# A change to a kernel

A Trainium2 kernel in raw Bass. Each change is traced through the code before it is run; then its result is given, and at the end why.

## The inputs

The reference program's inputs, by name, type and shape:

~~~text
x: float32 [64, 64, 256]
cond_1024: float32 [64, 256]
L0_cond_Wx: float32 [256, 1024]
L0_cond_Wh: float32 [256, 1024]
L0_cond_b: float32 [1024]
L0_ffn_w_gate: float32 [768, 256]
L0_ffn_w_up: float32 [768, 256]
L0_ffn_w_down: float32 [256, 768]
L1_cond_Wx: float32 [256, 256]
L1_cond_Wh: float32 [256, 256]
L1_cond_b: float32 [256]
L1_ffn_router_w: float32 [256, 8]
L1_ffn_router_b: float32 [8]
L1_ffn_sw1: float32 [256, 512]
L1_ffn_sb1: float32 [512]
L1_ffn_sw2: float32 [512, 256]
L1_ffn_sb2: float32 [256]
L1_ffn_rw1: float32 [8, 256, 512]
L1_ffn_rb1: float32 [8, 512]
L1_ffn_rw2: float32 [8, 512, 256]
L1_ffn_rb2: float32 [8, 256]
~~~

## The kernel

This version passes the check below. Parts that the changes do not touch are left out, as marked.

~~~python
from contextlib import ExitStack
import concourse.bass as bass
from concourse import mybir
ALU = mybir.AluOpType
ACT = mybir.ActivationFunctionType
AX = mybir.AxisListType
F32 = mybir.dt.float32
F16 = mybir.dt.float16
I16 = mybir.dt.int16
U16 = mybir.dt.uint16
I32 = mybir.dt.int32
U32 = mybir.dt.uint32
ds = bass.ds
P = 128
N = 64
T = 64
D = 256
KD = D // P
SC = KD * N
TILES = T // 2
GATES = 4 * D
I0 = 768
IT = I0 // P
# ... lines 24 to 28 left out
SUPER_T = T // SUPERS
CH = 4
PAIRS = TILES // 2
NEXT = ((0, 1), (2, 3), (4,), (5,))
BLOCK = 1024
BLOCKS = CH * IT
WBLK = 32
PIECES = 3 * I0 // P
QMAX = 32767.0
TINY = 1e-12
WS = 256.0
BIAS_SLOTS0 = GATES // P
# ... lines 41 to 49 stand in the diff
UROWS = HALVES * P
UNITS = T * N * TOP_K // UROWS + E - 1
DUMMY = E - 1
ROW = 2 * D + 2 * (SLOTS + 1)
W_AT = D
# ... lines 55 to 59 left out
K_DST, K_LANE, K_BASE, K_UNIT = 0, TILES, TILES + HALVES, TILES + HALVES + E
K_TRASH = K_UNIT + UNITS
K_COLS = K_TRASH + RING * HALVES
def mixed_layers(nc, a, rows_dram, out):
    with ExitStack() as ctx:
        def sb(name, shape, dt):
            return ctx.enter_context(nc.sbuf_tensor(name, shape, dt))
        def sem(name):
            return ctx.enter_context(nc.semaphore(name))
        ps = ctx.enter_context(nc.psum_tensor("ps", [P, 8, 512], F32))
        big = sb("big", [P, BLOCKS * BLOCK], F32)
        big16 = big[:, :].bitcast(F16)
        xn = sb("xn", [P, TILES, D], F32)
        xh = sb("xh", [P, T * SC], F16)
        xl = sb("xl", [P, T * SC], F16)
        xh_v = xh[:, :].rearrange("p (k t n) -> p k t n", k=KD, n=N)
        xl_v = xl[:, :].rearrange("p (k t n) -> p k t n", k=KD, n=N)
        wt_h = sb("wt_h", [P, PIECES, D], F16)
        wt_l = sb("wt_l", [P, PIECES, D], F16)
# ... lines 79 to 102 left out
        maxes = sb("maxes", [P, 4, 64], F32)
# ... lines 104 to 106 left out
        blk_s = sb("blk_s", [P, 3, 16], F32)
        mrow = sb("mrow", [P, 16], F32)
        before = sb("before", [P, E, E], F32)
# ... lines 110 to 134 left out
        wn = part(4096, PIECES * D).rearrange("p (q c) -> p q c", c=D)
# ... lines 136 to 145 left out
        wd = part(15488, 512)
        w16 = part(16000, 256).bitcast(I16)
        hs = part(16384, T * SC)
# ... lines 149 to 155 left out
        xs = tmp[:, 1024:2048].bitcast(F16).rearrange("p (s h d) -> p s h d", s=XRING, h=2)
        xt = tmp[:, 2048:3072].bitcast(F16).rearrange("p (s h k c) -> p s h k c", s=XRING, h=2, k=KD)
        stage = tmp[:, 0:2048].rearrange("p (m c) -> p m c", m=2)
        hf = [tmp[:, 2048 + 512 * i:2560 + 512 * i] for i in range(2)]
        EXP = 4096
        H1_AT = SLOTS * EXP
        def h1(part_, ht):
            at = H1_AT + part_ * 2048 + ht * 512
            return big16[:, at:at + 512]
        rows = wt_h[:, :, :].rearrange("p q c -> p (q c)")[:, 0:4 * ROW].rearrange("p (t c) -> p t c", c=ROW)
        empty = wt_l[:, :, :].rearrange("p q c -> p (q c)")[:, 0:ROW]
        rows32 = wt_h[:, :, :].rearrange("p q c -> p (q c)")[:, 0:4 * ROW].bitcast(F32).rearrange(
            "p (t c) -> p t c", c=ROW // 2)
        empty32 = empty.bitcast(F32)
        spare = wt_l[:, :, :].rearrange("p q c -> p (q c)").bitcast(F32)[:, 512:]
# ... lines 171 to 177 left out
        lg, zz, ee, rank = (spare[:, at:at + 4 * E].rearrange("p (t e) -> p t e", e=E) for at in range(384, 512, 4 * E))
# ... lines 179 to 181 left out
                for u in range(RING)]
        XT = 2 * KD * UROWS
        xrt = [xl[:, u * XT:(u + 1) * XT] for u in range(RING)]
        H = HT * UROWS
        h1r = [xl[:, RING * XT + 2 * u * H:RING * XT + 2 * (u + 1) * H] for u in range(2)]
# ... lines 187 to 195 stand in the diff
        prep_v = sem("prep_v")
        h_hi = sem("h_hi")
        h_lo = sem("h_lo")
        w0_hi = sem("w0_hi")
        f_done, ig_done, o_done = sem("f_done"), sem("ig_done"), sem("o_done")
# ... lines 201 to 207 stand in the diff
        wq_step = sem("wq_step")
        w_tr, wt_hi_done, wt_lo_done = sem("w_tr"), sem("wt_hi_done"), sem("wt_lo_done")
        m_col, m_row, m_top, m_all, m_step = (sem(s) for s in ("m_col", "m_row", "m_top", "m_all", "m_step"))
        xq_int, xq_hi, xq_lo = sem("xq_int"), sem("xq_hi"), sem("xq_lo")
        pair_done, pair_free_v, pair_free_a = sem("pair_done"), sem("pair_free_v"), sem("pair_free_a")
        gate_max = sem("gate_max")
        gate_q, gate_t, gate_s, gated, gated_max = (
            sem(s) for s in ("gate_q", "gate_t", "gate_s", "gated", "gated_max"))
        up_q, gated_q, prod, prod_max = sem("up_q"), sem("gated_q"), sem("prod"), sem("prod_max")
        o_int, o_hi, o_lo = sem("o_int"), sem("o_hi"), sem("o_lo")
        down, x2_new, x2_hi, x2_lo, x2_tr, x2_out = (
            sem(s) for s in ("down", "x2_new", "x2_hi", "x2_lo", "x2_tr", "x2_out"))
        e_hi, e_lo = sem("e_hi"), sem("e_lo")
        b1_tr, b1_ready = sem("b1_tr"), sem("b1_ready")
        r_sum, r_tanh, r_hi, r_lo = sem("r_sum"), sem("r_tanh"), sem("r_hi"), sem("r_lo")
        d_const, empty_made, d_rows = sem("d_const"), sem("empty_made"), sem("d_rows")
        d_fill = [sem(f"d_fill{e}") for e in range(E)]
        placed_sum, row_ps, row_copied, row_tail, row_idx, filled = (
            sem(s) for s in ("placed_sum", "row_ps", "row_copied", "row_tail", "row_idx", "filled"))
        table, rows_go, result_go = sem("table"), sem("rows_go"), sem("result_go")
        u_load = [sem(f"u_load{i}") for i in range(RING)]
        u_turned = [sem(f"u_turned{i}") for i in range(RING)]
        u_out = [sem(f"u_out{i}") for i in range(RING)]
        u_up, u_gelu, u_hi, u_lo, u_down, u_y, u_dst = (
            sem(s) for s in ("u_up", "u_gelu", "u_hi", "u_lo", "u_down", "u_y", "u_dst"))
        up1, gelu, split_lo, down1, added = (
            sem(s) for s in ("up1", "gelu", "split_lo", "down1", "added"))
        route, route_step, route_z, route_e, w9_done, w9_tr, w9t_done, route_c, carried = (
            sem(s) for s in ("route", "route_step", "route_z", "route_e", "w9_done", "w9_tr", "w9t_done", "route_c", "carried"))
# ... lines 237 to 247 left out
        def w0_parts():
            for hi, lo, raw, scale in ((wx_h, wx_l, wx_raw, WS), (wh_h, wh_l, wh_raw, WS / 2)):
                hv, lv, rv = (v.rearrange("p (k c) -> p k c", k=KD) for v in (hi, lo, raw))
# ... lines 251 to 253 left out
        out_rows = out[0:T * N, :].rearrange("(n j tt) d -> tt n j d", tt=2, n=N)
        block = ctx.enter_context(nc.Block())
        @block.sync
        def _(sp):
            sp.dma_start(cond_n[:, :], a["cond_1024"]).then_inc(d_cond, 16)
            def load_x(i):
                j0, j1 = X_CHUNKS[i:i + 2]
                for tt in range(2):
                    sp.dma_start(xn[tt * N:(tt + 1) * N, j0:j1, :],
                                 x_dram.rearrange("n (j tt) d -> tt n j d", tt=2)[tt, :, j0:j1, :]).then_inc(d_x[i], 16)
            load_x(0)
            for dst, name, done in ((wx_raw, "L0_cond_Wx", d_wx), (wh_raw, "L0_cond_Wh", d_wh)):
# ... lines 266 to 295 stand in the diff
                             a[name].rearrange("(k p) c -> p k c", p=P)).then_inc(d_rnn, 16)
            sp.dma_start(wr_raw[:, :].rearrange("p (k c) -> p k c", k=KD),
                         a["L1_ffn_router_w"].rearrange("(k p) c -> p k c", p=P)).then_inc(d_rnn, 16)
            sp.dma_start(rb_all[:, :], a["L1_ffn_router_b"].rearrange("(a e) -> a e", a=1).broadcast_to([P, E])).then_inc(d_rnn, 16)
            sp.dma_start(consts[:, :], a["consts"]).then_inc(d_const, 16)
            sp.dma_start(b1_n[0:E * HT, :], a["L1_ffn_rb1"].rearrange("e (h c) -> (e h) c", c=P)).then_inc(d_moe_small, 16)
            sp.dma_start(b1_n[E * HT:SLOTS * HT, :], a["L1_ffn_sb1"].rearrange("(h c) -> h c", c=P)).then_inc(d_moe_small, 16)
            for g in range(0, 3 * SLOTS, SLOTS):
                sp.dma_start(b2_raw[g:g + E, :], a["L1_ffn_rb2"]).then_inc(d_moe_small, 16)
                sp.dma_start(b2_raw[g + E:g + SLOTS, :], a["L1_ffn_sb2"].rearrange("(a c) -> a c", a=1)
                             ).then_inc(d_moe_small, 16)
# ... lines 307 to 310 left out
            def store_base(s):
                sp.wait_ge(added, 2 * s + 3)
                for tt in range(2):
                    sp.dma_start(out_rows[tt, :, 4 * s:4 * s + 4, :],
                                 xn[tt * N:(tt + 1) * N, 4 * s:4 * s + 4, :]).then_inc(d_base, 16)
            sp.wait_ge(o_lo, BLOCKS)
            for q in range(SLOTS):
# ... lines 318 to 320 left out
                for m, (dst, src) in enumerate(((st1, s1), (st2, s2))):
                    if q:
                        sp.wait_ge(e_lo, 2 * q + m - 1)
                    sp.dma_start(dst, src).then_inc(d_stage[m], 16)
# ... lines 325 to 328 left out
            sp.wait_ge(d_rows, 16 * (TOP_K * TILES + 1))
            sp.wait_ge(table, TABLE_STEPS)
            def load(i, u):
                tile = sp.value_load(unit_i[0:1, 1, ds(i, 1)], min_val=0, max_val=E * REGION // UROWS + DUMMY - 1)
                sp.dma_start_transpose(xrt[u].bitcast(I16).rearrange("p (q r) -> p q r", r=UROWS),
                                       rows_dram.rearrange("(a r) c -> a r c", r=UROWS)[
                                           ds(tile, 1), :, 0:2 * D].rearrange("a r c -> (a r) c")).then_inc(u_turned[u], 16)
                sp.dma_start(xr[u][:, :, 2 * D:ROW].bitcast(I16),
                             rows_dram.rearrange("(a h p) c -> p a h c", h=HALVES, p=P)[
                                 :, ds(tile, 1), :, 2 * D:ROW].rearrange("p a h c -> p (a h) c")).then_inc(u_load[u], 16)
            def refill(g, u):
                sp.wait_ge(u_dst, RING * g + u - RING + 1)
                load(RING * g + u, u)
            for i in range(E):
                sp.wait_ge(d_fill[i], 16 * HALVES)
# ... lines 344 to 347 left out
            with sp.Fori(E // RING, TURNS - 1) as g:
# ... lines 349 to 353 left out
        def _(pool):
# ... lines 355 to 357 left out
                n += 1
                ins.then_inc(const_step, 1)
                pool.wait_ge(const_step, n)
            step(pool.memset(ident[:, :], 0.0))
            step(pool.affine_select(out=ident[:, :], in_=ident[:, :], compare_op=ALU.not_equal, fill=1.0,
# ... lines 363 to 378 stand in the diff
            step(pool.tensor_copy(ident16[:, :], ident[:, :]))
            step(pool.memset(ones16[:, :], 1.0))
            step(pool.memset(tri16[:, :], 1.0))
# ... lines 382 to 391 stand in the diff
            pool.memset(empty32[:, DST_AT:DST_AT + 1], NOWHERE).then_inc(empty_made, 1)
            pool.wait_ge(empty_made, 2)
            pool.dma_start(rows_dram.rearrange("(a p) c -> p a c", p=P)[:, E * REGION // P:, :],
                           empty.bitcast(I16).unsqueeze(1).broadcast_to([P, DUMMY * HALVES, ROW])).then_inc(d_rows, 16)
            def to_rows(src, index, done):
# ... lines 397 to 412 left out
            with pool.Fori(0, SUPERS - 1) as s:
# ... lines 414 to 417 left out
            def results(g, count):
                for u in range(count):
# ... lines 420 to 422 left out
                    first = pool.value_load(unit_i[0:1, 2, ds(i, 1)], min_val=0, max_val=UNITS)
# ... lines 424 to 426 left out
                    for h in range(HALVES):
                        at = HALVES * u + h
# ... lines 429 to 432 left out
            for u in range(RING):
                pool.dma_start(out[T * N + u * UROWS:T * N + (u + 1) * UROWS, :].rearrange("(h p) d -> p h d", p=P),
                               empty32[:, 0:D].unsqueeze(1).broadcast_to([P, HALVES, D])).then_inc(u_out[u], OUT0)
            pool.wait_ge(table, TABLE_STEPS)
            pool.wait_ge(d_base, 16 * 2 * SUPERS)
# ... lines 438 to 443 left out
        def _(pe):
            pe.wait_ge(const_step, 3)
            pe.wait_ge(d_cond, 16)
# ... lines 447 to 449 left out
            def gate_ps(par, s):
                bank, at = (0, s) if s < 2 else (2, s - 2) if s < 6 else (4, s - 6)
# ... lines 452 to 457 left out
            def x_part(slot, par, half):
                for s in range(4 * half, 4 * half + 4):
                    g = GATE_ORDER[s]
                    for k in range(KD):
                        cols = slice(k * GATES + g * P, k * GATES + (g + 1) * P)
                        for w, h in ((wx_h, 0), (wx_l, 0), (wx_h, 1)):
                            mm = pe.matmul(gate_ps(par, s), w[:, cols], xt[:, slot, h, k, :], start=False, stop=False,
                                           skip_group_check=True)
                if half:
                    mm.then_inc(x_used, 1)
# ... lines 468 to 486 left out
            def lstm_turn(i, pieces, last):
                for r in range(STEPS):
                    q, u = r // 2, r % 2
                    h_part(STEPS * i + r, u, q % 2)
                    if not (last and q == XRING - 1):
                        n = (q + 1) % XRING
                        if u == 0:
# ... lines 494 to 501 stand in the diff
            pe.wait_ge(prep_v, PREP_X)
            biases(1)
            biases(0)
            pe.wait_ge(x_turned[0], 16)
# ... lines 506 to 517 stand in the diff
                pe.wait_ge(m_top, n + 1)
                pe.matmul(ps[:, 7, 256 + n:257 + n], ones_row[:, :], top[:, n:n + 1],
                          start=True, stop=True).then_inc(m_all, 1)
            def ffn_pass(first_piece, free, before_=None, maxima=(), chunk_ready=None):
                def chunk(cc, first):
                    if chunk_ready is not None:
                        pe.wait_ge(chunk_ready, 2 * cc + 2)
                    for it in range(IT):
                        pe.wait_ge(free[0], free[1] + 1 + IT * cc + it)
# ... lines 527 to 529 left out
                        for half in range(2):
                            o = ps[:, 2 * (it % 3) + half, :]
                            r = [v[:, :, ds(16 * cc + 8 * half, 8), :] for v in (xh_v, xl_v)]
                            n = 0
                            for k in range(KD):
                                for w, x in ((wt_h, 0), (wt_l, 0), (wt_h, 1)):
# ... lines 536 to 543 left out
                with pe.Fori(1, CH) as cc:
                    chunk(cc, False)
            spread(0)
            pe.wait_ge(wt_lo_done, PIECES // 2)
            ffn_pass(0, (pair_free_a, 0), chunk_ready=xq_lo)
            ffn_pass(IT, (pair_free_v, 0), pair_free_a, maxima=(1,))
            ffn_pass(IT, (pair_free_a, BLOCKS), pair_free_v, maxima=(2, 3))
            spread(4)
            def down_products(cc, j, it):
                pieces = slice(2 * IT + it // 2, 2 * IT + it // 2 + I0 // D + 1, I0 // D)
                cols = slice((it % 2) * P, (it % 2 + 1) * P)
                for h in range(2):
                    for w, x in ((wt_h, 0), (wt_l, 0), (wt_h, 1)):
                        at = (IT * cc + it) * 2 * BLOCK + x * BLOCK + (2 * j + h) * P
# ... lines 558 to 561 left out
            def x2_transpose(n, j, first):
# ... lines 563 to 565 left out
                for part_, v in enumerate((x2h[j], x2l[j])):
                    for k in range(KD):
                        for h in range(2):
                            at = part_ * 512 + k * 2 * P + h * P
# ... lines 570 to 572 left out
            def down_turn(cc, first):
                for j in range(4):
                    n = 4 * cc + j
                    pe.wait_ge(x2_new, n - 3)
                    for it in range(IT):
                        if j == 0:
                            pe.wait_ge(o_lo, IT * cc + it + 1)
# ... lines 580 to 593 left out
            pe.wait_ge(d_moe_small, 16 * 8)
            pe.transpose(ps[:, 7, 0:SLOTS * HT], b1_n[:, :], ident[0:SLOTS * HT, 0:SLOTS * HT]).then_inc(b1_tr, 1)
            pe.wait_ge(x2_out, SUPER_T // 4)
            def rnn_step(t, first=False):
# ... lines 598 to 609 left out
                def at(v, when):
# ... lines 611 to 627 left out
            def superchunk(c, with_rnn):
# ... lines 629 to 645 left out
                for ht in range(HT):
# ... lines 647 to 650 left out
                    for k in range(KD):
                        for low, x in ((0, 0), (1, 0), (0, 1)):
                            at = E * EXP + low * 1024 + k * H1 + ht * P
                            mm = pe.matmul(ps[:, ht, :], big16[:, at:at + P], rhs[x][:, k, :, :], start=n == 0, stop=n == 5)
                            n += 1
                            if ht == 0:
                                for _ in range(4):
                                    last = next(routing)
                    if ht == 0:
                        last.then_inc(route, 1)
# ... lines 661 to 672 left out
                for b in range(2):
                    for t2 in range(2):
                        for part_, v in enumerate((xh, xl)):
                            for k in range(KD):
                                at = t2 * 512 + part_ * D + k * P
# ... lines 678 to 681 left out
                def down(tt):
                    n = 0
                    for ht in range(HT):
                        for hp, wp in ((0, 0), (0, 1), (1, 0)):
                            at = E * EXP + 2048 + wp * 1024 + ht * D
# ... lines 687 to 729 left out
            def unit_up(i, g, u, e):
                pe.wait_ge(u_turned[u], 16 * g + 16)
                for ht in range(HT):
# ... lines 733 to 735 left out
                    for k in range(KD):
                        for low, x in ((0, 0), (1, 0), (0, 1)):
                            at = (x * KD + k) * UROWS
# ... lines 739 to 745 left out
            def unit_down(i, u, e):
# ... lines 747 to 750 left out
                for ht in range(HT):
                    for hp, wp in ((0, 0), (0, 1), (1, 0)):
                        for h in range(HALVES):
                            at = hp * H + ht * UROWS + h * P
# ... lines 755 to 760 left out
            def units(g, last):
                now = expert(RING * g)
                count = LAST if last else RING
                for u in range(count):
                    i = RING * g + u
                    if not (last and u + 1 >= count):
# ... lines 767 to 771 left out
            with pe.Fori(1, TURNS - 1) as g:
# ... lines 773 to 775 left out
        def _(act):
            b0 = a["L0_cond_b"].rearrange("(g c) -> g c", c=P)
            b1 = a["L1_cond_b"].rearrange("(g c) -> g c", c=P)
            for half in range(2):
                at = half * BIAS_SLOTS0
                act.dma_start(braw0[at:at + 2, :], b0[2:4, :]).then_inc(d_b, 16)
                act.dma_start(braw0[at + 2:at + 4, :], b0[0:2, :]).then_inc(d_b, 16)
                act.dma_start(braw0[at + 4:at + 6, :], b0[6:8, :]).then_inc(d_b, 16)
                act.dma_start(braw0[at + 6:at + 8, :], b0[4:6, :]).then_inc(d_b, 16)
                at = half * BIAS_SLOTS1
                act.dma_start(braw1[at:at + BIAS_SLOTS1, :], b1).then_inc(d_b, 16)
# ... lines 787 to 791 left out
            def lstm_step(t, u, par):
                act.wait_ge(f_done, t + 1)
                act.activation(gc[:, 0:SC].rearrange("p (g n) -> p g n", n=N), of_step(0, par, u, 2 * P), ACT.Tanh,
                               scale=1 / WS).then_inc(f_tanh, 1)
                act.wait_ge(ig_done, t + 1)
                act.activation(gc[:, SC:3 * SC].rearrange("p (g n) -> p g n", n=N), of_step(2, par, u, 4 * P), ACT.Tanh,
                               scale=1 / WS).then_inc(ig_tanh, 1)
                act.wait_ge(o_done, t + 1)
                act.activation(og.rearrange("p (g n) -> p g n", n=N), of_step(4, par, u, 2 * P), ACT.Tanh,
# ... lines 801 to 806 stand in the diff
                for r in range(STEPS):
                    q = r // 2
                    lstm_step(STEPS * i + r, r % 2, q % 2)
                    if r % 2 == 0 and not (last and q == XRING - 1):
                        preset((q + 1) % 2, 4, 6, 8, o_preset)
# ... lines 812 to 822 stand in the diff
                    act.wait_ge(d_wh, 16)
                act.activation(hi, raw, ACT.Copy, scale=scale).then_inc(w0_hi, 1)
            act.wait_ge(bias_ps, 1)
            for bank, s0, s1 in ((0, 0, 2), (2, 2, 6), (4, 6, 8)):
# ... lines 827 to 838 stand in the diff
                    act.wait_ge(xq_lo, c - 1)
                act.activation(qb[c % 2], hs[:, c * BLOCK:(c + 1) * BLOCK], ACT.Copy, scale=col(C_IH)).then_inc(xq_int, 1)
            def pair(it):
                return ps[:, 2 * (it % 3):2 * (it % 3) + 2, :].rearrange("p b c -> p (b c)")
            def blk(p):
                return big[:, ds(p * BLOCK, BLOCK)]
# ... lines 845 to 847 left out
            with act.Fori(0, CH) as cc:
                for it in range(IT):
                    act.wait_ge(pair_done, IT * cc + it + 1)
                    act.activation(blk(IT * cc + it), pair(it), ACT.Copy, scale=col(C_U)).then_inc(pair_free_a, 1)
            act.wait_ge(m_step, 9)
            act.wait_ge(pair_free_a, 3 + BLOCKS)
            with act.Fori(0, CH) as cc:
                for it in range(IT):
                    p = IT * cc + it
                    act.wait_ge(gated, p + 1)
                    act.activation(qb[it % 2], blk(p), ACT.Copy, scale=col(C_IG)).then_inc(gate_q, 1)
# ... lines 859 to 863 left out
                    act.activation(sq[it % 2], blk(p), ACT.Copy, bias=32768.0, scale=32768.0).then_inc(gate_s, 1)
            act.wait_ge(m_step, 18)
            with act.Fori(0, CH) as cc:
                for it in range(IT):
                    p = IT * cc + it
                    act.wait_ge(pair_done, 2 * BLOCKS + p + 1)
                    act.wait_ge(prod, p + 1)
                    act.activation(qb[it % 2], pair(it), ACT.Copy, scale=col(C_FU)).then_inc(pair_free_a, 1)
                    act.activation(tmp_i[:, (2 + it % 2) * BLOCK:(3 + it % 2) * BLOCK], blk(p), ACT.Copy,
                                   scale=col(C_F2)).then_inc(gated_q, 1)
            act.wait_ge(m_step, 23)
            def o_integers(p, it, first):
                if not first:
                    act.wait_ge(o_lo, p - 1)
                act.activation(qb[it % 2], blk(p), ACT.Copy, scale=col(C_F3)).then_inc(o_int, 1)
            def x2_high(n, j, first):
# ... lines 880 to 882 left out
                act.activation(x2h[j], xn[:, ds(2 * n, 2), :].rearrange("p t c -> p (t c)"), ACT.Copy).then_inc(x2_hi, 1)
# ... lines 884 to 906 left out
            act.activation(b1_t[:, :], ps[:, 7, 0:SLOTS * HT], ACT.Copy).then_inc(b1_ready, 1)
            act.wait_ge(b1_ready, 1)
            def rnn_tanh(t):
                act.wait_ge(r_sum, t + 1)
                act.activation(hr[:, :], ps[:, 6, 0:SC], ACT.Tanh, scale=1 / WS).then_inc(r_tanh, 1)
            def expert_high(q, e, m):
                act.wait_ge(d_stage[m], 16 * q + 16)
                act.activation(big16[:, ds(e * EXP + m * 2048, 1024)], stage[:, m, :], ACT.Copy,
                               scale=WS).then_inc(e_hi, 1)
# ... lines 916 to 922 left out
            def superchunk(c, with_rnn):
# ... lines 924 to 929 left out
                def rows_out(b):
                    act.wait_ge(row_ps, 2 * c + b + 1)
                    act.wait_ge(d_rows, 16 + 128 * c)
                    act.activation(rows[:, 2 * b:2 * b + 2, 0:2 * D],
                                   ps[:, b, :].bitcast(F16).rearrange("p (t c) -> p t c", t=2),
                                   ACT.Copy).then_inc(row_copied, 1)
# ... lines 936 to 991 left out
        def _(dve):
# ... lines 993 to 1003 left out
            def split(hi, lo, src, scale):
                prep(dve.tensor_scalar(hi, src, scale, None, ALU.mult))
                dve.wait_ge(prep_v, n_prep)
                prep(dve.scalar_tensor_tensor(out=lo, in0=src, scalar=scale, in1=hi, op0=ALU.mult, op1=ALU.subtract))
            prep(dve.memset(cell, 0.0))
            dve.wait_ge(const_step, 2)
            def selector(sel, neg, slots, width, scales):
                low, high = ident[0:2 * slots, 0:slots], ident[0:2 * slots, slots:2 * slots]
                v = sel[:, :].rearrange("q (s n) -> q s n", n=width)
                prep(dve.tensor_tensor(v, low.unsqueeze(2).broadcast_to([2 * slots, slots, width]),
                                       high.unsqueeze(2).broadcast_to([2 * slots, slots, width]), ALU.add))
                prep(dve.tensor_reduce(neg[:, :], high, AX.X, ALU.add))
# ... lines 1016 to 1018 left out
                    prep(dve.tensor_scalar(sel[:, s0 * width:s1 * width], sel[:, s0 * width:s1 * width], f, None, ALU.mult))
            selector(sel0, nlow0, BIAS_SLOTS0, P, ((0, 4, WS / 2), (4, 6, WS), (6, 8, WS / 2)))
            selector(sel1, nlow1, BIAS_SLOTS1, N, ((0, BIAS_SLOTS1, WS),))
            dve.wait_ge(cond_t, 1)
            c0 = ps[:, 6, 0:SC]
            dve.tensor_scalar(hb[:, 0, 0, :], c0, 2.0, None, ALU.mult).then_inc(h_hi, 1)
# ... lines 1025 to 1031 stand in the diff
                prep(dve.scalar_tensor_tensor(out=br[:, :], in0=bh[:, :], scalar=neg[:, 0:1], in1=raw[:, :],
                                              op0=ALU.mult, op1=ALU.add))
            for i, (hi, lo, raw, scale) in enumerate(w0_parts()):
                dve.wait_ge(w0_hi, i + 1)
                prep(dve.scalar_tensor_tensor(out=lo, in0=raw, scalar=scale, in1=hi, op0=ALU.mult, op1=ALU.subtract))
                if i == 1:
                    dve.wait_ge(d_b, 16 * 10)
                    dve.wait_ge(prep_v, 10)
                    bias(bhi0, brow0, braw0, nlow0)
# ... lines 1041 to 1054 stand in the diff
                dve.wait_ge(c_tanh, t + 1)
                dve.wait_ge(o_tanh, t + 1)
                hi, h = hb[:, 1 - u, 0, :], hs[:, ds(t * SC, SC)]
                dve.scalar_tensor_tensor(out=hi, in0=og, scalar=1.0, in1=tc,
                                         op0=ALU.add, op1=ALU.mult).then_inc(h_hi, 1)
                dve.scalar_tensor_tensor(out=h, in0=og, scalar=1.0, in1=tc,
                                         op0=ALU.add, op1=ALU.mult).then_inc(hs_done, 1)
# ... lines 1062 to 1105 stand in the diff
                dve.tensor_reduce(top[:, n:n + 1], ps[0:1, 7, 0:P], AX.X, ALU.max).then_inc(m_top, 1)
                dve.wait_ge(m_all, n + 1)
                return ps[:, 7, 256 + n:257 + n]
            n_step = 0
            def mstep(ins):
                nonlocal n_step
# ... lines 1112 to 1119 stand in the diff
            mstep(dve.memset(col(C_R), 0.0))
            assert n_step == 4
            for c in range(8):
                dve.wait_ge(xq_int, c + 1)
                hi, lo = (v[:, :, 8 * c:8 * c + 8, :].rearrange("p k t n -> p t k n") for v in (xh_v, xl_v))
# ... lines 1125 to 1127 left out
                dve.tensor_tensor(lo, q, hi, ALU.subtract).then_inc(xq_lo, 1)
            dve.wait_ge(d_rnn, 64)
            split(rx_h[:, :], rx_l[:, :], rx_raw, WS)
            split(rh_h[:, :], rh_l[:, :], rh_raw, WS)
            split(wr_h[:, :], wr_l[:, :], wr_raw[:, :], WS)
            assert n_prep == PREP1
            dve.wait_ge(d_moe_small, 16 * 8)
            prep(dve.tensor_copy(b2_hi[:, :], b2_raw[:, :]))
            prep(dve.tensor_reduce(nlow2[:, :], ident[0:3 * SLOTS, 2 * SLOTS:3 * SLOTS], AX.X, ALU.add))
# ... lines 1137 to 1141 left out
            prep(dve.memset(w9[:, :, E:SLOTS], 1 / WS))
            def pair(it):
                return ps[:, 2 * (it % 3):2 * (it % 3) + 2, :].rearrange("p b c -> p (b c)")
            def blk(p):
                return big[:, ds(p * BLOCK, BLOCK)]
            def abs_max(out_, in_):
                return dve.tensor_reduce(out_, in_, AX.X, ALU.max, apply_absolute_value=True)
            with dve.Fori(0, CH) as cc:
                for it in range(IT):
                    dve.wait_ge(pair_free_a, 3 + IT * cc + it + 1)
                    abs_max(maxes[:, 1, ds(IT * cc + it, 1)], blk(IT * cc + it)).then_inc(gate_max, 1)
# ... lines 1153 to 1160 left out
            with dve.Fori(0, CH) as cc:
                for it in range(IT):
                    p = IT * cc + it
                    dve.wait_ge(pair_done, BLOCKS + p + 1)
                    abs_max(maxes[:, 2, ds(p, 1)], pair(it)).then_inc(pair_free_v, 1)
# ... lines 1166 to 1168 left out
                    abs_max(maxes[:, 3, ds(p, 1)], blk(p)).then_inc(gated_max, 1)
# ... lines 1170 to 1183 left out
            with dve.Fori(0, CH) as cc:
                for it in range(IT):
# ... lines 1186 to 1191 left out
                    abs_max(maxes[:, 1, ds(p, 1)], blk(p)).then_inc(prod_max, 1)
# ... lines 1193 to 1200 left out
            def o_split(p, it):
# ... lines 1202 to 1206 left out
                dve.tensor_tensor(lo, qb[it % 2], hi, ALU.subtract).then_inc(o_lo, 1)
            def down_turn(cc, first, last):
                for j in range(4):
# ... lines 1210 to 1215 left out
                    dve.tensor_tensor(x2l[j], tiles, x2h[j], ALU.subtract).then_inc(x2_lo, 1)
# ... lines 1217 to 1225 left out
            def rnn_split(t):
# ... lines 1227 to 1231 left out
                dve.tensor_tensor(lo, new, hi, ALU.subtract).then_inc(r_lo, 1)
            def expert_low(q, e, m):
                dve.wait_ge(e_hi, 2 * q + m + 1)
                at = e * EXP + m * 2048
                dve.scalar_tensor_tensor(out=big16[:, ds(at + 1024, 1024)], in0=stage[:, m, :], scalar=WS,
                                         in1=big16[:, ds(at, 1024)], op0=ALU.mult,
                                         op1=ALU.subtract).then_inc(e_lo, 1)
# ... lines 1239 to 1249 left out
            def superchunk(c, with_rnn):
# ... lines 1251 to 1259 left out
                def hidden(ht):
                    dve.wait_ge(gelu, 4 + 4 * c + ht + 1)
                    dve.tensor_tensor(h1(1, ht), hf[ht % 2], h1(0, ht), ALU.subtract).then_inc(split_lo, 1)
                def weights():
# ... lines 1264 to 1272 left out
                    dve.scalar_tensor_tensor(out=w9x[:, :, SLOTS:2 * SLOTS], in0=w9[:, :, :], scalar=WS * WS,
                                             in1=w9x[:, :, 0:SLOTS], op0=ALU.mult, op1=ALU.subtract).then_inc(w9_done, 1)
                    dve.wait_ge(d_rows, 16 + 128 * c)
                    dve.tensor_copy(rows32[:, :, W_AT:W_AT + SLOTS], w9[:, :, :]).then_inc(row_tail, 1)
                    dve.tensor_copy(rows32[:, :, DST_AT:DST_AT + 1],
                                    consts[:, ds(K_DST + 4 * c, 4)].unsqueeze(2)).then_inc(row_tail, 1)
# ... lines 1279 to 1284 left out
                dve.tensor_tensor(zz[:, :, :], lg[:, :, :], over_e(mrow[:, 0:4]), ALU.subtract).then_inc(route_z, 1)
# ... lines 1286 to 1292 left out
                for tt in range(4):
                    last = dve.tensor_tensor(cmp_a[:, tt, :, :], cmp_a[:, tt, :, :], before[:, :, :], ALU.mult)
# ... lines 1295 to 1388 left out
            def unit_split(i, u):
                for b in range(2):
# ... lines 1391 to 1398 left out
                    dve.tensor_tensor(lo, hfr[u % 2][:, cols], hi, ALU.subtract).then_inc(u_lo, 1)
# ... lines 1400 to 1452 left out
~~~

## The check

Each version is built for the chip and then run in the instruction-level simulator with its race detector on. The run must end, and the outputs must be finite and agree with the reference within bounds. A version can fail by a data race, a semaphore race, a deadlock, NaN or inf, wrong values, a read of memory that it has not written, or a refusal by the build. The simulator fills memory that was never written with NaN and refuses most reads of bytes that still belong to an earlier tile. The race detector takes semaphore waits and drains, with what follows from them, as order. Queue order serves between TensorE's matmuls and transposes, except in the row-tile case below; on another engine it does not order a compute instruction's write after an earlier compute instruction's read, whatever the distance. It also counts as data races, when nothing orders them, two engines on one PSUM bank and 32-partition quadrant, reads included; two matmuls from different row tiles of one tiling mode into one bank and quadrant; and two Pool instructions in which different Q7 cores both read or both write the same 16 partitions, the cores being counted from each operand's start partition. A wait on an engine's compute instruction covers its earlier compute instructions. Most reads of SBUF or PSUM bytes last written under another tensor's name are refused, padding included.

## Change 1, to the kernel above

~~~diff
--- before.py
+++ after.py
@@ -41,9 +41,12 @@
 BIAS_SLOTS1 = D // P
 GATE_ORDER = [2, 3, 0, 1, 6, 7, 4, 5]
 XRING = 4
+AHEAD = XRING - 1
 STEPS = 2 * XRING
 EARLY_FILLS = 2
 X_CHUNKS = (0, 2, 6, 12, 20, TILES)
+LATE = PIECES // 2 - 4
+PIECE_AT = {1: ((0, 2, 4, 4, 5, 6),), 2: ((0, 1, 2, 3, 3, 4), (4, 5, 6, 7, 7, 8))}
 REGION = T * N
 TOP_K = 2
 HALVES = 2
@@ -187,9 +190,10 @@
         hfr = [tmp[:, 2048 + u * H:2048 + (u + 1) * H] for u in range(2)]
         yr = [tmp[:, u * HALVES * D:(u + 1) * HALVES * D] for u in range(RING)]
         reached = tmp[:, 3328:3328 + UNITS * E].rearrange("p (i e) -> p i e", e=E)
-        d_cond, d_wx, d_wh, d_b, d_ffn, d_rnn, d_moe_small, d_base = (
-            sem(s) for s in ("d_cond", "d_wx", "d_wh", "d_b", "d_ffn", "d_rnn", "d_moe_small", "d_base"))
+        d_cond, d_wx, d_wh, d_b, d_rnn, d_moe_small, d_base = (
+            sem(s) for s in ("d_cond", "d_wx", "d_wh", "d_b", "d_rnn", "d_moe_small", "d_base"))
         d_stage = [sem("d_stage1"), sem("d_stage2")]
+        d_ffn = [sem(f"d_ffn{i}") for i in range(3)]
         d_x = [sem(f"d_x{i}") for i in range(len(X_CHUNKS) - 1)]
         const_step = sem("const_step")
         cond_t = sem("cond_t")
@@ -201,7 +205,7 @@
         f_tanh, ig_tanh, o_tanh, c_tanh = sem("f_tanh"), sem("ig_tanh"), sem("o_tanh"), sem("c_tanh")
         fc_done, ig_prod, c_done, hs_done, hmax_done = (
             sem(s) for s in ("fc_done", "ig_prod", "c_done", "hs_done", "hmax_done"))
-        x_split, x_used = sem("x_split"), sem("x_used")
+        x_high, x_low, x_used = sem("x_high"), sem("x_low"), sem("x_used")
         bias_ps, bias_kept, fig_preset, o_preset = (
             sem(s) for s in ("bias_ps", "bias_kept", "fig_preset", "o_preset"))
         x_turned = [sem(f"x_turned{i}") for i in range(XRING)]
@@ -266,30 +270,28 @@
                 sp.dma_start(dst.rearrange("p (k c) -> p k c", k=KD),
                              a[name].rearrange("(k p) c -> p k c", p=P)).then_inc(done, 16)
             def turn_x(j):
-                sp.wait_ge(x_split, 2 * j + 2)
+                sp.wait_ge(x_low, j + 1)
                 if j >= XRING:
                     sp.wait_ge(x_used, j - XRING + 1)
                 sp.dma_start_transpose(xt[:, j % XRING, :, :, :].rearrange("p h k c -> p (h k) c"),
                                        xs[:, j % XRING, :, :].rearrange("p h d -> p (h d)")
                                        ).then_inc(x_turned[j % XRING], 16)
             load_x(1)
-            for j in range(2):
-                turn_x(j)
+            turn_x(0)
+            turn_x(1)
             load_x(2)
-            for j in range(2, 4):
-                turn_x(j)
+            turn_x(2)
+            turn_x(3)
             load_x(3)
-            for j in range(4, 6):
-                turn_x(j)
-            sp.dma_start(wn[:, 0:IT, :], a["L0_ffn_w_gate"].rearrange("(q p) c -> p q c", p=P)).then_inc(d_ffn, 16)
+            turn_x(4)
+            load_x(4)
+            sp.dma_start(wn[:, 0:IT, :], a["L0_ffn_w_gate"].rearrange("(q p) c -> p q c", p=P)).then_inc(d_ffn[0], 16)
+            turn_x(5)
+            sp.dma_start(wn[:, IT:2 * IT, :], a["L0_ffn_w_up"].rearrange("(q p) c -> p q c", p=P)).then_inc(d_ffn[1], 16)
             turn_x(6)
-            sp.dma_start(wn[:, IT:2 * IT, :], a["L0_ffn_w_up"].rearrange("(q p) c -> p q c", p=P)).then_inc(d_ffn, 16)
-            turn_x(7)
             sp.dma_start(wn[:, 2 * IT:3 * IT, :].rearrange("p (o s) c -> p o (s c)", o=KD),
-                         a["L0_ffn_w_down"].rearrange("(o p) c -> p o c", p=P)).then_inc(d_ffn, 16)
-            turn_x(8)
-            load_x(4)
-            for j in range(9, TILES):
+                         a["L0_ffn_w_down"].rearrange("(o p) c -> p o c", p=P)).then_inc(d_ffn[2], 16)
+            for j in range(7, TILES):
                 turn_x(j)
             for dst, name in ((rx_raw, "L1_cond_Wx"), (rh_raw, "L1_cond_Wh")):
                 sp.dma_start(dst.rearrange("p (k c) -> p k c", k=KD),
@@ -363,16 +365,6 @@
                                     base=0, pattern=[[-1, P]], channel_multiplier=1))
             pool.memset(ones_row[:, :], 1.0).then_inc(const_step, 1)
             n += 1
-            pool.wait_ge(d_x[0], 32)
-            def split_x(j):
-                if j >= XRING:
-                    pool.wait_ge(x_turned[j % XRING], 16 * (j // XRING))
-                pool.tensor_copy(xs[:, j % XRING, 0, :], xn[:, j, :]).then_inc(x_split, 1)
-                pool.wait_ge(x_split, 2 * j + 1)
-                pool.tensor_tensor(xs[:, j % XRING, 1, :], xn[:, j, :], xs[:, j % XRING, 0, :],
-                                   ALU.subtract).then_inc(x_split, 1)
-            for j in range(2):
-                split_x(j)
             step(pool.memset(before[:, :, :], 1.0))
             step(pool.affine_select(out=before[:, :, :], in_=before[:, :, :], compare_op=ALU.is_gt, fill=0.0,
                                     base=0, pattern=[[1, E], [-1, E]], channel_multiplier=0))
@@ -382,10 +374,6 @@
             step(pool.affine_select(out=tri16[:, :], in_=tri16[:, :], compare_op=ALU.is_gt, fill=0.0, base=0,
                                     pattern=[[1, P]], channel_multiplier=-1))
             assert n == CONSTS, n
-            for c in range(1, len(X_CHUNKS) - 1):
-                pool.wait_ge(d_x[c], 32)
-                for j in range(X_CHUNKS[c], X_CHUNKS[c + 1]):
-                    split_x(j)
             pool.wait_ge(down, PAIRS)
             pool.memset(empty[:, :], 0.0).then_inc(empty_made, 1)
             pool.wait_ge(empty_made, 1)
@@ -494,8 +482,10 @@
                             pe.wait_ge(x_turned[n], 16 * i + 16 * (1 + (q + 1) // XRING))
                         pe.wait_ge(o_preset if u else fig_preset, XRING * i + q + 1)
                         x_part(n, n % 2, u)
-                    if r % 4 == 3 and r // 4 < len(pieces):
-                        pe.wait_ge(wq_step, 5 * pieces[r // 4] + 5)
+                    for n, w in enumerate(pieces):
+                        if r != PIECE_AT[len(pieces)][n][3]:
+                            continue
+                        pe.wait_ge(wq_step, 5 * w + 5)
                         for c in range(4):
                             mm = pe.transpose(ps[:, 6, c * P:(c + 1) * P], wd[:, c * P:(c + 1) * P], ident[:, :])
                         mm.then_inc(w_tr, 1)
@@ -506,12 +496,11 @@
             x_part(0, 0, 0)
             x_part(0, 0, 1)
             pe.wait_ge(prep_v, PREP0)
-            with pe.Fori(0, 2) as i:
-                lstm_turn(i, (), False)
-            with pe.Fori(2, 6) as i:
-                lstm_turn(i, (2 * i - 4, 2 * i - 3), False)
-            lstm_turn(6, (8,), False)
-            lstm_turn(7, (), True)
+            lstm_turn(0, (), False)
+            with pe.Fori(1, 1 + LATE) as i:
+                lstm_turn(i, (i - 1,), False)
+            lstm_turn(6, (LATE, LATE + 1), False)
+            lstm_turn(7, (LATE + 2, LATE + 3), True)
             def spread(n):
                 pe.wait_ge(m_col, n + 1)
                 pe.transpose(ps[0:1, 7, 0:P], colmax[:, n:n + 1], ident[:, :]).then_inc(m_row, 1)
@@ -801,6 +790,10 @@
                                scale=1 / WS).then_inc(o_tanh, 1)
                 act.wait_ge(c_done, t + 1)
                 act.activation(tc, cell, ACT.Tanh, scale=0.5).then_inc(c_tanh, 1)
+            def x_up(j, slot, turn):
+                if not (isinstance(turn, int) and turn == 0):
+                    act.wait_ge(x_turned[slot], 16 * turn)
+                act.activation(xs[:, slot, 0, :], xn[:, ds(j, 1), :].rearrange("p a c -> p (a c)"), ACT.Copy).then_inc(x_high, 1)
             def preset(par, bank, s0, s1, done):
                 act.activation(ps[:, bank + par, 0:(s1 - s0) * P], bias_rows[:, s0 * P:s1 * P], ACT.Copy).then_inc(done, 1)
             def lstm_turn(i, pieces, last=False):
@@ -812,11 +805,17 @@
                     if r % 2 == 1 and not (last and q >= XRING - 2):
                         act.activation(ps[:, q % 2, 0:2 * P], bias_rows[:, 0:2 * P], ACT.Copy)
                         preset(q % 2, 2, 2, 6, fig_preset)
-                    if r % 4 == 3 and r // 4 < len(pieces):
-                        w = pieces[r // 4]
+                    if r % 2 == 0 and not (last and q >= 1):
+                        x_up(XRING * i + q + AHEAD, (q + AHEAD) % XRING, i + (q + AHEAD) // XRING)
+                    for n, w in enumerate(pieces):
+                        if r != PIECE_AT[len(pieces)][n][4]:
+                            continue
                         act.wait_ge(w_tr, w + 1)
                         act.activation(wt_h[:, ds(2 * w, 2), :], ps[:, 6, :].rearrange("p (q c) -> p q c", q=2), ACT.Copy,
                                        scale=WS).then_inc(wt_hi_done, 1)
+            act.wait_ge(d_x[0], 32)
+            x_up(0, 0, 0)
+            x_up(1, 1, 0)
             act.wait_ge(d_wx, 16)
             for i, (hi, lo, raw, scale) in enumerate(w0_parts()):
                 if i == 2:
@@ -827,12 +826,16 @@
                 act.activation(bias_rows[:, s0 * P:s1 * P], ps[:, bank + 1, 0:(s1 - s0) * P], ACT.Copy).then_inc(bias_kept, 1)
             act.wait_ge(bias_kept, 3)
             act.sem_inc(fig_preset, 1)
-            with act.Fori(0, 2) as i:
-                lstm_turn(i, ())
-            with act.Fori(2, 6) as i:
-                lstm_turn(i, (2 * i - 4, 2 * i - 3))
-            lstm_turn(6, (8,))
-            lstm_turn(7, (), True)
+            act.wait_ge(d_x[1], 32)
+            x_up(2, 2, 0)
+            act.wait_ge(d_x[2], 32)
+            lstm_turn(0, ())
+            for c in range(3, len(X_CHUNKS) - 1):
+                act.wait_ge(d_x[c], 32)
+            with act.Fori(1, 1 + LATE) as i:
+                lstm_turn(i, (i - 1,))
+            lstm_turn(6, (LATE, LATE + 1))
+            lstm_turn(7, (LATE + 2, LATE + 3), True)
             act.wait_ge(m_step, 2)
             for c in range(8):
                 if c >= 2:
@@ -1025,7 +1028,13 @@
             dve.wait_ge(h_hi, 1)
             dve.scalar_tensor_tensor(out=hb[:, 0, 1, :], in0=c0, scalar=2.0, in1=hb[:, 0, 0, :],
                                      op0=ALU.mult, op1=ALU.subtract).then_inc(h_lo, 1)
+            def x_down(j, slot):
+                dve.wait_ge(x_high, j + 1)
+                dve.tensor_tensor(xs[:, slot, 1, :], xn[:, ds(j, 1), :].rearrange("p a c -> p (a c)"), xs[:, slot, 0, :],
+                                  ALU.subtract).then_inc(x_low, 1)
             split(r0[:, 0, :], r0[:, 1, :], c0, 1.0)
+            x_down(0, 0)
+            x_down(1, 1)
             def bias(bh, br, raw, neg):
                 prep(dve.tensor_copy(bh[:, :], raw[:, :]))
                 dve.wait_ge(prep_v, n_prep)
@@ -1041,14 +1050,14 @@
                     assert n_prep == PREP_X
             bias(bhi1, brow1, braw1, nlow1)
             assert n_prep == PREP0
-            def lstm_step(t, u):
+            def lstm_step(t, u, pair):
                 dve.wait_ge(f_tanh, t + 1)
                 dve.scalar_tensor_tensor(out=igfc[:, SC:2 * SC], in0=gc[:, 0:SC], scalar=1.0, in1=cell,
                                          op0=ALU.add, op1=ALU.mult).then_inc(fc_done, 1)
+                dve.wait_ge(fc_done, t + 1)
                 dve.wait_ge(ig_tanh, t + 1)
                 dve.scalar_tensor_tensor(out=igfc[:, 0:SC], in0=gc[:, SC:2 * SC], scalar=1.0, in1=gc[:, 2 * SC:3 * SC],
                                          op0=ALU.add, op1=ALU.mult).then_inc(ig_prod, 1)
-                dve.wait_ge(fc_done, t + 1)
                 dve.wait_ge(ig_prod, t + 1)
                 dve.scalar_tensor_tensor(out=cell, in0=igfc[:, SC:2 * SC], scalar=0.5, in1=igfc[:, 0:SC],
                                          op0=ALU.mult, op1=ALU.add).then_inc(c_done, 1)
@@ -1062,44 +1071,51 @@
                 dve.wait_ge(hs_done, t + 1)
                 dve.wait_ge(h_hi, t + 2)
                 dve.tensor_tensor(hb[:, 1 - u, 1, :], h, hi, ALU.subtract).then_inc(h_lo, 1)
-                dve.tensor_reduce(maxes[:, 0, ds(t, 1)], h, AX.X, ALU.max, apply_absolute_value=True).then_inc(hmax_done, 1)
-            def lstm_turn(i, pieces):
+                if u:
+                    dve.tensor_reduce(maxes[:, 0, ds(pair, 1)], hs[:, ds((t - 1) * SC, 2 * SC)], AX.X, ALU.max,
+                                      apply_absolute_value=True).then_inc(hmax_done, 1)
+            def lstm_turn(i, pieces, last=False):
                 s16, i16 = blk_s[:, 0, :], blk_s[:, 1, :]
-                for r in range(STEPS):
-                    lstm_step(STEPS * i + r, r % 2)
-                    if r // 4 >= len(pieces):
-                        continue
-                    w = pieces[r // 4]
-                    raw = wn[:, ds(2 * w, 2), :].rearrange("p q (b c) -> p (q b) c", c=WBLK)
-                    if r % 4 == 0:
-                        dve.tensor_reduce(blk_s[:, 2, :], raw, AX.X, ALU.max,
-                                          apply_absolute_value=True).then_inc(wq_step, 1)
-                        dve.wait_ge(wq_step, 5 * w + 1)
-                        dve.tensor_scalar(s16, blk_s[:, 2, :], 1 / 7.0, TINY, ALU.mult, ALU.max).then_inc(wq_step, 1)
-                        dve.wait_ge(wq_step, 5 * w + 2)
-                        dve.reciprocal(i16, s16).then_inc(wq_step, 1)
-                    if r % 4 == 1:
-                        dve.wait_ge(wq_step, 5 * w + 3)
-                        dve.tensor_tensor(w16.rearrange("p (b c) -> p b c", c=WBLK), raw,
-                                          i16.unsqueeze(2).broadcast_to([P, 16, WBLK]), ALU.mult).then_inc(wq_step, 1)
-                    if r % 4 == 2:
-                        dve.wait_ge(wq_step, 5 * w + 4)
-                        dve.tensor_tensor(wd.rearrange("p (b c) -> p b c", c=WBLK),
-                                          w16.rearrange("p (b c) -> p b c", c=WBLK),
-                                          s16.unsqueeze(2).broadcast_to([P, 16, WBLK]), ALU.mult).then_inc(wq_step, 1)
-                    if r % 4 == 3:
-                        dve.wait_ge(wt_hi_done, w + 1)
-                        dve.scalar_tensor_tensor(out=wt_l[:, ds(2 * w, 2), :],
-                                                 in0=ps[:, 6, :].rearrange("p (q c) -> p q c", q=2), scalar=WS,
-                                                 in1=wt_h[:, ds(2 * w, 2), :], op0=ALU.mult,
-                                                 op1=ALU.subtract).then_inc(wt_lo_done, 1)
-            with dve.Fori(0, 2) as i:
-                lstm_turn(i, ())
-            dve.wait_ge(d_ffn, 48)
-            with dve.Fori(2, 6) as i:
-                lstm_turn(i, (2 * i - 4, 2 * i - 3))
-            lstm_turn(6, (8,))
-            lstm_turn(7, ())
+                for r in range(STEPS + 1):
+                    q = r // 2
+                    if r < STEPS:
+                        lstm_step(STEPS * i + r, r % 2, XRING * i + q)
+                    if r % 2 and not (last and q >= 1):
+                        x_down(XRING * i + q + AHEAD, (q + AHEAD) % XRING)
+                    for n, w in enumerate(pieces):
+                        raw = wn[:, ds(2 * w, 2), :].rearrange("p q (b c) -> p (q b) c", c=WBLK)
+                        at = PIECE_AT[len(pieces)][n]
+                        if r == at[0]:
+                            dve.tensor_reduce(blk_s[:, 2, :], raw, AX.X, ALU.max,
+                                              apply_absolute_value=True).then_inc(wq_step, 1)
+                            dve.wait_ge(wq_step, 5 * w + 1)
+                            dve.tensor_scalar(s16, blk_s[:, 2, :], 1 / 7.0, TINY, ALU.mult, ALU.max).then_inc(wq_step, 1)
+                            dve.wait_ge(wq_step, 5 * w + 2)
+                            dve.reciprocal(i16, s16).then_inc(wq_step, 1)
+                        if r == at[1]:
+                            dve.wait_ge(wq_step, 5 * w + 3)
+                            dve.tensor_tensor(w16.rearrange("p (b c) -> p b c", c=WBLK), raw,
+                                              i16.unsqueeze(2).broadcast_to([P, 16, WBLK]), ALU.mult).then_inc(wq_step, 1)
+                        if r == at[2]:
+                            dve.wait_ge(wq_step, 5 * w + 4)
+                            dve.tensor_tensor(wd.rearrange("p (b c) -> p b c", c=WBLK),
+                                              w16.rearrange("p (b c) -> p b c", c=WBLK),
+                                              s16.unsqueeze(2).broadcast_to([P, 16, WBLK]), ALU.mult).then_inc(wq_step, 1)
+                        if r == at[5]:
+                            dve.wait_ge(wt_hi_done, w + 1)
+                            dve.scalar_tensor_tensor(out=wt_l[:, ds(2 * w, 2), :],
+                                                     in0=ps[:, 6, :].rearrange("p (q c) -> p q c", q=2), scalar=WS,
+                                                     in1=wt_h[:, ds(2 * w, 2), :], op0=ALU.mult,
+                                                     op1=ALU.subtract).then_inc(wt_lo_done, 1)
+            x_down(2, 2)
+            lstm_turn(0, ())
+            dve.wait_ge(d_ffn[0], 16)
+            dve.wait_ge(d_ffn[1], 16)
+            with dve.Fori(1, 1 + LATE) as i:
+                lstm_turn(i, (i - 1,))
+            dve.wait_ge(d_ffn[2], 16)
+            lstm_turn(6, (LATE, LATE + 1))
+            lstm_turn(7, (LATE + 2, LATE + 3), True)
             def greatest(n, row, cols):
                 dve.tensor_reduce(colmax[:, n:n + 1], maxes[:, row, 0:cols], AX.X, ALU.max).then_inc(m_col, 1)
                 dve.wait_ge(m_row, n + 1)
@@ -1112,8 +1128,8 @@
                 n_step += 1
                 ins.then_inc(m_step, 1)
                 dve.wait_ge(m_step, n_step)
-            dve.wait_ge(hmax_done, T)
-            m = greatest(0, 0, T)
+            dve.wait_ge(hmax_done, T // 2)
+            m = greatest(0, 0, T // 2)
             mstep(dve.tensor_scalar(col(C_SH), m, 1 / QMAX, 2 * TINY, ALU.mult, ALU.max))
             mstep(dve.reciprocal(col(C_IH), col(C_SH)))
             mstep(dve.tensor_scalar(col(C_U), col(C_SH), 0.5 / WS, None, ALU.mult))
~~~

### Trace

1. The hunks, in diff order.
   - Constants: AHEAD=3, LATE=18//2-4=5, and PIECE_AT.
   - Semaphores: `d_ffn` becomes three and `x_split` becomes `x_high`/`x_low`.
   - SP: `turn_x` waits `x_low`; `load_x(4)` and the three `wn` loads move earlier.
   - Pool: every `split_x` goes, with its `d_x` and `x_turned` waits.
   - PE: piece transposes into bank 6 follow PIECE_AT; turns are 0, Fori 1..5, 6, 7.
   - ACT: `x_up` writes the high half of `xs`; `wt_h` copies are rescheduled; `d_x` waits are added.
   - DVE: `x_down` writes the low half; one `hmax` reduce runs per two steps; the `fc_done` wait moves; piece steps use `STEPS + 1` trips.
   - `greatest(0, 0, T // 2)`.

2. Tile coverage. Static calls make tiles 0, 1, 2. A turn makes `XRING * i + q + AHEAD`: turn 0 gives 3..6, turn 1 gives 7..10, turn 6 gives 27..30, and turn 7 keeps q=0 only, giving 31. That is 32 tiles. Slot (q+3)%4 equals j%4, as 4i drops out. DVE uses the same j and slot at r=2q+1, under the guard `last and q >= 1`. At its extra r=8, `r % 2` is 0, so nothing is made.

3. Does ACT overwrite `xs` while the transpose DMA reads it? `x_up` waits `x_turned[slot]` for 16*(i+(q+3)//4). For j=4 (turn 0, q=1) that is 16, meaning tile 0 was turned. For j=17 (turn 3, q=2, slot 1) it is 64, so tiles 1, 5, 9, 13. For j=31 it is 112, so seven uses of slot 3. Each is exactly the preceding occupant. That DMA itself waited `x_low`, so DVE's read of the old high half is behind it too. DVE's low-half write waits `x_high` j+1, which ACT raises after the same wait. Closed.

4. Can two transposes be in flight on one `x_turned` semaphore? `turn_x(j+4)` needs `x_low` j+5, hence `x_up(j+4)`, hence the full count for tile j. The increments do not mix. The shared-semaphore hazard the Trainium skill describes in its DMA page does not arise.

5. Is `xn` loaded before each read? Chunks are 0-1, 2-5, 6-11, 12-19, 20-31. ACT waits `d_x[0]` for tiles 0 and 1, `d_x[1]` for tile 2, and `d_x[2]` before turn 0, which reads up to tile 6. It waits `d_x[3]` and `d_x[4]` before turn 1. DVE inherits these through `x_high`. Each wait is 32, matching the two DMAs of a chunk.

6. Does any such wait close a cycle? Before turn 0, `d_x[2]` needs SP past `turn_x(1)`, thus `x_low` 2. DVE issues `x_down(1, 1)` right after the r0 split, and ACT's `x_up(1, 1, 0)` comes before its weight work. `x_down(2, 2)` needs ACT past `bias_kept`; DVE has by then issued all PREP0 work, so PE's biases can run. After turn 0, `load_x(4)` needs `turn_x(4)`: `x_low` 5 comes from turn 0, r=3, and `x_used` 1 from `x_part(0, 0, 1)`. `d_ffn[1]` needs `turn_x(5)`: `x_low` 6 from r=5, `x_used` 2 from PE's turn 0, r=1. `d_ffn[2]` needs `x_low` 7 from r=7. No cycle.

7. PE consumption. At r=2q PE needs tile 4i+q+1, made two pairs earlier. At turn 7, q=2 it needs tile 31, made at turn 7, r=1. `turn_x(31)` needs `x_used` 28, tile 27, whose second half PE issues at turn 6, q=2, u=1. Closed.

8. Do the earlier `wn` loads overwrite live raw weights? The first follows `turn_x(4)`, so `x_low` 5, which DVE raises after `lstm_step(3)` and all prep. The raw readers on ACT precede DVE's low parts through `w0_hi`. The gate load is behind them whatever the hidden aliases among those prep buffers.

9. Piece counts. Turns 1..5 take pieces 0..4, turn 6 takes 5 and 6, turn 7 takes 7 and 8: nine pieces, so `wt_lo_done` reaches 9. Pieces 0..5 use `wn` rows 0..11, gate and up, behind `d_ffn[0]` and `[1]`. Pieces 6..8 use rows 12..17, behind `d_ffn[2]`. `wq_step` ends at 45. At r=4 of turn 6 piece 5's low part comes first in the enumeration, then piece 6's reduce.

10. Bank 6 and `wd` reuse. One-piece turn: DVE writes `wd` at r=4, PE transposes at r=4 after wait 5w+5, ACT copies at r=5 after `w_tr`, DVE reads at r=6 after `wt_hi_done`. Two-piece turn: 2, 3, 3, 4 and 6, 7, 7, 8. PE's next write waits for DVE's next `wd`, issued after the low-part read, so it is covered. ACT's next read is behind PE. The next `wd` write follows a `wt_hi_done` wait, which covers PE's old read. PE stopping at r=4 needs only DVE's step 4, which needs no later PE work. At r=8 DVE needs ACT's and PE's r=7 only. No collision or deadlock.

11. Is `blk_s` rewritten under an unfinished DVE read? The s16 write waits 5(w+1)+1, the new reduce's increment, which covers the earlier `wd` product. The reduce's own slot was last read by `tensor_scalar`, covered by wait 5w+2. The i16 and w16 writes come after later waits. Closed.

12. The reduce. At odd t DVE has waited `hs_done` t+1, covering both 128-column rows from (t-1)*SC. Pair t//2 runs 0..31, `hmax_done` reaches 32, and `greatest` reads columns 0..31, so the unwritten 32..63 stay unread. The moved `fc_done` wait still precedes the `cell` update; its ACT producer is independent of that order.

13. Removed Pool work. `ones_row` is now followed at once by `memset(before)`. PE's wait for 3 could see later increments, but both come from one engine, later ones cover earlier ones, and the tensors differ. Pool's constants no longer wait for anything of x.

14. Legality. ACT copies fp32 to fp16 in SBUF. DVE subtracts with both SBUF inputs from partition 0, as the Trainium skill's Vector page asks. The `n` reused in PE's enumeration is reassigned before each `x_part`. Semaphores grow by three; the printed names stay under the 256 on the core, of which some are reserved.

15. Forecast. The riskiest new access is ACT's write to `xs[:, slot, 0, :]` over a slot a DMA may read; `act.wait_ge(x_turned[slot], 16 * turn)` closes it. No fault was found, so a pass is forecast. What remains is the hidden lines.

Verdict before the run: it passes the check (chance of passing: 88 in 100).

### Result

The version passed the check. It also gave the right result on a Trainium2 chip.

## Why change 1 passed

A near version deadlocked:

~~~text
DeadlockException: Deadlock detected!
simulate(): machine quiescent with 57 timeline(s) still parked — deadlock:
  core 0 I-11073: parked on SemWait { wait: SyncWait { sync_type: semaphore, id: 146, ant_name: Some("wq_step"), wait_mode: sem_ge_imm, wait_value: Some(31), wait_reg: None }, receive_overhead_ns: 7 }
  core 0 I-149: parked on SemWait { wait: SyncWait { sync_type: semaphore, id: 136, ant_name: Some("x_low"), wait_mode: sem_ge_imm, wait_value: Some(29), wait_reg: None }, receive_overhead_ns: 0 }
[cut]
~~~

From that version to this one (the hunks that bear on the fault; 2 others are left out):

~~~diff
--- before.py
+++ after.py
@@ -47,4 +47,5 @@
 X_CHUNKS = (0, 2, 6, 12, 20, TILES)
 LATE = PIECES // 2 - 4
+PIECE_AT = {1: ((0, 2, 4, 4, 5, 6),), 2: ((0, 1, 2, 3, 3, 4), (4, 5, 6, 7, 7, 8))}
 REGION = T * N
 TOP_K = 2
@@ -1073,12 +1077,14 @@
             def lstm_turn(i, pieces, last=False):
                 s16, i16 = blk_s[:, 0, :], blk_s[:, 1, :]
-                for r in range(STEPS):
+                for r in range(STEPS + 1):
                     q = r // 2
-                    lstm_step(STEPS * i + r, r % 2, XRING * i + q)
+                    if r < STEPS:
+                        lstm_step(STEPS * i + r, r % 2, XRING * i + q)
                     if r % 2 and not (last and q >= 1):
                         x_down(XRING * i + q + AHEAD, (q + AHEAD) % XRING)
                     for n, w in enumerate(pieces):
                         raw = wn[:, ds(2 * w, 2), :].rearrange("p q (b c) -> p (q b) c", c=WBLK)
-                        if r == n:
+                        at = PIECE_AT[len(pieces)][n]
+                        if r == at[0]:
                             dve.tensor_reduce(blk_s[:, 2, :], raw, AX.X, ALU.max,
                                               apply_absolute_value=True).then_inc(wq_step, 1)
@@ -1087,14 +1093,14 @@
                             dve.wait_ge(wq_step, 5 * w + 2)
                             dve.reciprocal(i16, s16).then_inc(wq_step, 1)
-                        if r == n + 2:
+                        if r == at[1]:
                             dve.wait_ge(wq_step, 5 * w + 3)
                             dve.tensor_tensor(w16.rearrange("p (b c) -> p b c", c=WBLK), raw,
                                               i16.unsqueeze(2).broadcast_to([P, 16, WBLK]), ALU.mult).then_inc(wq_step, 1)
-                        if r == n + 4:
+                        if r == at[2]:
                             dve.wait_ge(wq_step, 5 * w + 4)
                             dve.tensor_tensor(wd.rearrange("p (b c) -> p b c", c=WBLK),
                                               w16.rearrange("p (b c) -> p b c", c=WBLK),
                                               s16.unsqueeze(2).broadcast_to([P, 16, WBLK]), ALU.mult).then_inc(wq_step, 1)
-                        if r == n + 6:
+                        if r == at[5]:
                             dve.wait_ge(wt_hi_done, w + 1)
                             dve.scalar_tensor_tensor(out=wt_l[:, ds(2 * w, 2), :],
~~~

The easiest place to break is the piece counter in turns 6 and 7, where two pieces share one DVE loop and one semaphore. Each piece adds five to `wq_step`, and its waits are absolute, such as `dve.wait_ge(wq_step, 5 * w + 1)`. The code therefore requires all five increments of piece w before piece w+1 meets its first wait.

The near version started the second piece at `r == n`, one trip after the first. Turn 6 begins at 25. Piece 5 raises it to 28 at r=0, and piece 6's reduce raises it to 29 at r=1. DVE then waits for 31, while the two missing increments stand later on the same queue. The message shows exactly `wq_step` at 31. It also shows `x_low` at 29: `x_down` of tile 27 made it 28, and tile 28's is due at r=3.

Here `PIECE_AT` gives `(0, 1, 2, 3, 3, 4), (4, 5, 6, 7, 7, 8)`. Piece 5 adds 3, 1 and 1 at r=0, 1 and 2, reaching 30. Piece 6's reduce at r=4 makes 31. Piece 6's low part falls at r=8, which `range(STEPS + 1)` reaches, while `if r < STEPS:` skips the step itself. Turn 7 repeats this from 35 to 45.

The trace in hindsight. The forecast was right. Steps 9 and 10 carry it: nine pieces, a final 45, and the stage slots 2, 3, 3, 4 and 6, 7, 7, 8. They never set 30 against the wait for 31, the count on which the near version stopped, and step 15 named the `xs` slot as the riskiest place instead.

Step 12 is false in "its ACT producer": `fc_done` is incremented by DVE's own `scalar_tensor_tensor`.

Step 8's "whatever the hidden aliases" rested on left-out lines. The pass settles that doubt for the simulator, and the correct chip result adds support. The counts in steps 2, 3, 5, 6 and 7 hold on recount.

To carry over. When work items sharing one counter with absolute waits are rescheduled to overlap, add up the increments already issued at each item's first wait, leaving out those that stand later on the waiting engine's own queue.
